# A change to a kernel

A Trainium2 kernel in raw Bass. Each change is traced through the code before it is run; then its result is given, and at the end why.

## The inputs

The reference program's inputs, by name, type and shape:

~~~text
x: float32 [2, 1024, 256]
ctx_1024: float32 [2, 77, 256]
g_xattn: float32 [1]
g_ffn: float32 [1]
L0_xattn_Wq: float32 [256, 256]
L0_xattn_bq: float32 [256]
L0_xattn_Wk: float32 [256, 256]
L0_xattn_bk: float32 [256]
L0_xattn_Wv: float32 [256, 256]
L0_xattn_bv: float32 [256]
L0_ffn_gamma: float32 [256]
L0_ffn_beta: float32 [256]
L0_ffn_router_w: float32 [8, 256]
L0_ffn_W1: float32 [8, 256, 1024]
L0_ffn_W2: float32 [8, 1024, 256]
~~~

## The kernel

This version passes the check below. Parts that the changes do not touch are left out, as marked.

~~~python
from contextlib import ExitStack
import concourse.bass as bass
from concourse import mybir
ALU = mybir.AluOpType
ACT = mybir.ActivationFunctionType
AX = mybir.AxisListType
F32, F16, BF16, I32 = mybir.dt.float32, mybir.dt.float16, mybir.dt.bfloat16, mybir.dt.int32
P = 128
B, S, D = 2, 1024, 256
C = 77
KD = D // P
NT = B * S // P
G = 4
NG = NT // G
E, H = 8, 1024
HC = H // P
TOP = 2
PAIRS = TOP * NT
TILES = (TOP * B * S + E * (P - 1)) // P
EPS = 1e-5
TEMP = 1.5
BETA = 1.0 / D ** 0.5
FILL = [[1], [2], [3], [4, 5], [6, 7]]
LATE_UPPER = [[8, 9, 10], [], [11], [12], [13], [14], [15]]
LATE_LOWER = [[8, 9], [10], [11], [12], [13], [14], [15]]
W_SCALE, X_SCALE, H_SCALE = 64.0, 16.0, 16.0
CHUNK = KD * H
NW = 2 * E
NSTAGE = 3
PEELED = len(LATE_LOWER)
STAGED = 10
WARM = [20, [0, 10, 0, 0], 10, 14, 0, 4, 4]
UNUSED = TOP * B * S
SURE = 37
BODY = 6
def gated_attention_moe(nc, x, ctx, g_x, g_f, wq, bq, wk, bk, wv, bv, gamma, beta, router, w1, w2, out):
    with ExitStack() as stack:
        def sb(name, shape, dt=F32):
            return stack.enter_context(nc.sbuf_tensor(name, shape, dt))
        def sem(name):
            return stack.enter_context(nc.semaphore(name))
        u_rows = nc.dram_tensor("u_rows", [B * S, D], F32, kind="Internal").ap()
        z_rows = nc.dram_tensor("z_rows", [B * S + P, D], F32, kind="Internal").ap()
        w_rows = nc.dram_tensor("w_rows", [UNUSED + P, 1], F32, kind="Internal").ap()
        ps = stack.enter_context(nc.psum_tensor("ps", [P, 8, 512], F32))
        w_hi = sb("w_hi", [P, NW * CHUNK], F16)
        w_lo = sb("w_lo", [P, NW * CHUNK], F16)
        stage = sb("stage", [P, NSTAGE, CHUNK])
        xs = sb("xs", [P, NT, D])
        arena = sb("arena", [P, 7168])
        def view(start, cols, dt=F32):
            return arena[:, start:start + cols].bitcast(dt) if dt != F32 else arena[:, start:start + cols]
        xT = view(1024, KD * 512).rearrange("p (k t) -> p k t", k=KD)
# ... lines 54 to 62 left out
        wqT = late_lo[:, 1536:2048].rearrange("p (m d) -> p m d", m=KD)
        ctx_sb = late_hi[:, 0:512].rearrange("p (b d) -> p b d", b=B)
        xn = [ap.rearrange("p (i d) -> p i d", i=G) for ap in (view(0, G * D), late_lo[:, 0:G * D])]
        rows = late_hi[:, 512:768]
        ctxT = late_hi[:, 768:768 + KD * B * C].rearrange("p (k c) -> p k c", k=KD)
        kT = late_hi[:, 1088:1088 + KD * B * C].rearrange("p (k c) -> p k c", k=KD)
        at_tile = view(0, PAIRS * TILES // 2, BF16).rearrange("p (k t a) -> p k t a", k=TOP, t=NT)
        coded = view(640, PAIRS * 2 * TILES // 2, BF16).rearrange("p (k t c a) -> p k t c a", k=TOP, t=NT, c=2)
        at_lane = view(1920, PAIRS * P // 2, BF16).rearrange("p (n b) -> p n b", n=PAIRS)
        tot = view(3968, E * NT).rearrange("p (e t) -> p e t", e=E)
        cum = view(4096, E * NT).rearrange("p (e t) -> p e t", e=E)
        pos = view(4224, NT * E).rearrange("p (t e) -> p t e", e=E)
        picked = view(4352, PAIRS * E).rearrange("p (k t e) -> p k t e", k=TOP, t=NT)
        ecmp = view(4608, TILES * E)[0:1].rearrange("p (a e) -> p a e", a=TILES)
        slot = view(4920, 3 * PAIRS).rearrange("p (n c) -> p n c", n=3)
        slot_i = view(5016, 3 * PAIRS, I32).rearrange("p (n c) -> p n c", n=3)
        code = view(5112, 2 * TILES).rearrange("p (n c) -> p n c", n=2)
        dstf = view(5190, 2 * TILES).rearrange("p (n c) -> p n c", n=2)
        slot_i2 = view(5308, TILES, I32)
        etab_f = view(5268, TILES)[0:1]
        ug = view(0, 3 * D).rearrange("p (s d) -> p s d", s=3)
        xf = view(768, D).rearrange("p (k t) -> p k t", k=KD)
        xh = view(1024, 3 * D // 2, F16).rearrange("p (s k t) -> p s k t", s=3, k=KD)
        xl = view(1408, 3 * D // 2, F16).rearrange("p (s k t) -> p s k t", s=3, k=KD)
        hh = view(1792, 3 * H // 2, F16).rearrange("p (s h) -> p s h", s=3)
        hl = view(3328, 3 * H // 2, F16).rearrange("p (s h) -> p s h", s=3)
        ys = view(4864, 3 * D).rearrange("p (s d) -> p s d", s=3)
        w1_here = xs[:].rearrange("p t d -> p (t d)").bitcast(F16).rearrange("p (b c n) -> p b c n", b=2, c=2)
        ident = sb("ident", [P, P])
        before = sb("before", [P, P], BF16)
        ones_b = sb("ones_b", [P, P], BF16)
        ones_f = sb("ones_f", [P, P])
        lane_no = sb("lane_no", [P, P], BF16)
        tile_no = sb("tile_no", [P, TILES])
        choice_lane = sb("choice_lane", [P, TOP])
        expert_no = sb("expert_no", [P, G, E])
        ttile_no = sb("ttile_no", [P, NT])
        unused_row = sb("unused_row", [P, TILES])
        expo = sb("expo", [P, G])
        vectors = sb("vectors", [P, D + 2 + B * C + E])
# ... lines 103 to 105 left out
        tg = sb("tg", [P, 2])
# ... lines 107 to 123 left out
        top = sb("top", [P, NT, E])
# ... lines 125 to 127 left out
        edge = sb("edge", [P, E + 1])
        ecnt = sb("ecnt", [P, 4, E])
        ecnt_i = sb("ecnt_i", [P, 2, E], I32)
        pair = sb("pair", [P, TILES], I32)
        src = sb("src", [P, TILES], I32)
        dst = sb("dst", [P, TILES], I32)
        slot_w = sb("slot_w", [P, 3])
        etab = sb("etab", [1, TILES + 1], I32)
        smx = sb("smx", [P, 2, NT])
        wts = sb("wts", [P, TOP, NT])
        x_in = [sem(f"x_in{g}") for g in range(NG)]
        rows_in, wq_in, wk_in, wv_in, vectors_in = (sem(n) for n in ("rows_in", "wq_in", "wk_in", "wv_in", "vectors_in"))
        x_biased = sem("x_biased")
# ... lines 141 to 150 left out
        warm_made, res_coded = sem("warm_made"), sem("res_coded")
        u_written = [sem(f"u_written{g}") for g in range(NG)]
        u_turned, uT_made = sem("u_turned"), sem("uT_made")
        logits_done, logits_read, ranked = sem("logits_done"), sem("logits_read"), sem("ranked")
        counted, coded_made, coded_out, index_made = (sem(n) for n in ("counted", "coded_made", "coded_out", "index_made"))
        res_made = sem("res_made")
        w_centred, w_exped = sem("w_centred"), sem("w_exped")
        at_tile_made, lanes_made, etab_made, codes_made = (
            sem(n) for n in ("at_tile_made", "lanes_made", "etab_made", "codes_made"))
        dve_step = sem("dve_step")
        gathered = [sem(f"gathered{s}") for s in range(3)]
        scattered = [sem(f"scattered{s}") for s in range(3)]
        uT_ready, xf_made, xh_made, x_ready = sem("uT_ready"), sem("xf_made"), sem("xh_made"), sem("x_ready")
        h_ready, silu_done = sem("h_ready"), sem("silu_done")
        hh_made, split_done = sem("hh_made"), sem("split_done")
        y_ready, y_out = sem("y_ready"), sem("y_out")
        z_written, weights_made, w_written, dst_made, all_added, out_written = (
            sem(n) for n in ("z_written", "weights_made", "w_written", "dst_made", "all_added", "out_written"))
        weighed = [sem(f"weighed{s}") for s in range(3)]
        w1_in = [sem(f"w1_in{b}") for b in range(2)]
        N_ROWS, N_VECTORS = 6, 3
        N_CONST = 10
        x_view = x.rearrange("b (p i) d -> b p i d", p=P)
        u_view = u_rows.rearrange("(p t) d -> p t d", p=P)
        def group(ap, g):
            return ap[g // 2, :, G * (g % 2):G * (g % 2) + G, :]
        def weight_source(n):
            e = n // 2
            if n % 2 == 0:
                return w1[e].rearrange("(k p) n -> p k n", p=P)
            return w2[e].rearrange("(c p) n -> p c n", p=P)
        def run_tiles(eng, engine, step, finish):
            for j in range(PEELED):
                step(j, j % BODY, j // 3, (j + 1) // 2)
            turns = (SURE - PEELED) // BODY
            with eng.Fori(0, turns) as i:
                for t in range(BODY):
                    step(i * BODY + (PEELED + t), (PEELED + t) % BODY, i * (BODY // 3) + (PEELED + t) // 3,
                         i * (BODY // 2) + (PEELED + t + 1) // 2)
            for j in range(PEELED + BODY * turns, SURE):
                step(j, j % BODY, j // 3, (j + 1) // 2)
            eng.wait_ge(etab_made, 1)
            with eng.If(tiles_used(engine) > SURE):
                for j in range(SURE, TILES):
                    step(j, j % BODY, j // 3, (j + 1) // 2)
                finish(TILES)
            with eng.Else():
                finish(SURE)
        def tiles_used(engine):
            return nc.values_load(etab[0:1, TILES:TILES + 1], engines=(engine,), min_val=0, max_val=TILES,
                                  skip_runtime_bounds_check_because="a count of tiles, which the shapes bound")
        def late(which, j):
            return which[j] if isinstance(j, int) and j < PEELED else []
        block = stack.enter_context(nc.Block())
        @block.sync
        def _(sp):
            def load_x(g):
                sp.dma_start(xs[:, G * g:G * g + G, :], group(x_view, g)).then_inc(x_in[g], 16)
            load_x(0)
            for w_sb, w, landed in ((wk_sb, wk, wk_in), (wq_sb, wq, wq_in), (wv_sb, wv, wv_in)):
                sp.dma_start(w_sb, w.rearrange("(k p) n -> p k n", p=P)).then_inc(landed, 16)
            load_x(1)
            for g in range(2, NG):
                load_x(g)
            def load_weights(n):
                if n >= NSTAGE:
                    if n > NSTAGE:
                        sp.wait_ge(w_hi_made, n - NSTAGE)
                    sp.wait_ge(w_lo_made, n - NSTAGE + 1)
                shape = "p (k n) -> p k n"
                sp.dma_start(stage[:, n % NSTAGE].rearrange(shape, k=KD if n % 2 == 0 else HC),
                             weight_source(n)).then_inc(w_in[n % NSTAGE], 16)
            def place(j):
                return nc.values_load(etab[0:1, bass.ds(j, 1)] if not isinstance(j, int) else etab[0:1, j:j + 1],
                                      engines=(mybir.EngineType.SP,), min_val=0, max_val=(E - 1) * 2 * CHUNK,
                                      skip_runtime_bounds_check_because="the table's entries are clamped to the experts")
            def fetch(j, phase, turn, copies):
                if isinstance(j, int) and j == 0:
                    return
                if isinstance(j, int):
                    sp.wait_ge(w_lo_made, 2 * min(j, E - 1) + 1)
                at, b = place(j), phase % 2
                if not isinstance(j, int) or j > 2:
                    sp.wait_ge(h_ready, j * 2 - 2)
                sp.dma_start(w1_here[:, b, 0], w_hi[:, bass.ds(at, CHUNK)]).then_inc(w1_in[b], 16)
                sp.dma_start(w1_here[:, b, 1], w_lo[:, bass.ds(at, CHUNK)]).then_inc(w1_in[b], 16)
                if isinstance(j, int) and STAGED + j < NW:
                    load_weights(STAGED + j)
            for n in range(STAGED + 1):
                load_weights(n)
            sp.wait_ge(etab_made, 1)
            sp.wait_ge(z_written, 32)
            run_tiles(sp, mybir.EngineType.SP, fetch, lambda n: None)
            sp.wait_ge(all_added, 1)
            for b in range(B):
                sp.dma_start(out[b].rearrange("(p i) d -> p i d", p=P),
                             z_rows[0:B * S].rearrange("(p b i) d -> b p i d", p=P, b=B)[b]).then_inc(out_written, 16)
            sp.wait_ge(out_written, 16 * B)
        @block.gpsimd
        def _(pool):
# ... lines 251 to 263 left out
            def power_x(g):
                pool.wait_ge(stats1, g + 1)
                pool.tensor_tensor(rstd1[:, g % 2], var1[:, g % 2], expo[:], ALU.pow).then_inc(pow1, 1)
                if g >= 2:
                    pool.wait_ge(pow1, g + 1)
                    pool.tensor_tensor(x_bias[:, g % 2], x_bias[:, g % 2], rstd1[:, g % 2], ALU.mult).then_inc(x_biased, 1)
            def power_x2(g):
                pool.wait_ge(stats2, g + 1)
                pool.tensor_tensor(rstd2[:, 0, g], var2[:, 0, g], expo[:], ALU.pow).then_inc(pow_chain, 1)
                pool.wait_ge(pow_chain, g + 1)
                pool.tensor_tensor(u_bias[:, g], less_mean[:, g], rstd2[:, 0, g], ALU.mult).then_inc(pow2, 1)
                pool.tensor_tensor(rstd2[:, 1, g], var2[:, 1, g], expo[:], ALU.pow).then_inc(pow3, 1)
            power_x(0)
            power_x(1)
            pool.memset(edge[:, 0:1], 0.0).then_inc(const_made, 1)
            pool.memset(before[:], 1.0).then_inc(const_chain, 1)
            pool.wait_ge(const_chain, 2)
            pool.affine_select(out=before[:], in_=before[:], compare_op=ALU.is_gt, fill=0.0, base=0,
                               pattern=[[1, P]], channel_multiplier=-1).then_inc(const_made, 1)
            def numbers(ap, pattern, base, channel):
                pool.iota(ap, pattern=pattern, base=base, channel_multiplier=channel,
                          allow_small_or_imprecise_dtypes=True).then_inc(const_made, 1)
# ... lines 286 to 295 left out
            for k in range(TOP):
                pool.wait_ge(at_tile_made, k + 1)
                pool.tensor_tensor(coded[:, k, :, 1], at_tile[:, k],
                                   ttile_no[:].unsqueeze(2).to_broadcast([P, NT, TILES]), ALU.mult).then_inc(codes_made, 1)
            def gather(j):
                col = min(j, TILES - 1)
                pool.indirect_dma_start(out=ug[:, j % 3], out_offset=None, in_=u_rows,
                                        in_offset=bass.IndirectOffsetOnAxis(ap=src[:, col:col + 1], axis=0)
                                        ).then_inc(gathered[j % 3], 16)
            for g in range(NG):
                pool.wait_ge(u_written[g], 16)
            pool.wait_ge(index_made, 1)
            for j in range(3):
                gather(j)
            def weigh(j):
                pool.indirect_dma_start(out=slot_w[:, j % 3:j % 3 + 1], out_offset=None, in_=w_rows,
                                        in_offset=bass.IndirectOffsetOnAxis(ap=pair[:, j:j + 1], axis=0)
                                        ).then_inc(weighed[j % 3], 16)
            pool.wait_ge(w_written, 32)
            for j in range(3):
                weigh(j)
            pool.wait_ge(z_written, 32)
            pool.wait_ge(dst_made, 1)
            def add_rows(j):
                pool.wait_ge(y_out, j + 1)
                if j > 0:
                    pool.wait_ge(scattered[(j - 1) % 3], 16 * ((j - 1) // 3 + 1))
                pool.indirect_dma_start(out=z_rows, out_offset=bass.IndirectOffsetOnAxis(ap=dst[:, j:j + 1], axis=0),
                                        in_=ys[:, j % 3], in_offset=None, compute_op=ALU.add).then_inc(scattered[j % 3], 16)
            pool.wait_ge(uT_ready, 1)
            gather(3)
            for j in range(SURE):
                if j + 4 < TILES:
                    pool.wait_ge(uT_ready, j + 2)
                    gather(j + 4)
                add_rows(j)
                if j + 3 < TILES:
                    weigh(j + 3)
            pool.wait_ge(etab_made, 1)
            with pool.If(tiles_used(mybir.EngineType.Pool) > SURE):
                pool.wait_ge(uT_ready, TILES - 2)
                gather(TILES)
                for j in range(SURE, TILES):
                    add_rows(j)
                pool.wait_ge(scattered[(TILES - 1) % 3], 16 * ((TILES - 1) // 3 + 1))
            with pool.Else():
                pool.wait_ge(scattered[(SURE - 1) % 3], 16 * ((SURE - 1) // 3 + 1))
                for j in range(SURE, TILES):
                    pool.wait_ge(gathered[j % 3], 16 * (j // 3 + 1))
                    pool.wait_ge(weighed[j % 3], 16 * (j // 3 + 1))
            pool.memset(edge[:, E:E + 1], 0.0).then_inc(all_added, 1)
        @block.scalar
        def _(act):
            def upper(n):
                act.wait_ge(w_in[n % NSTAGE], 16 * (n // NSTAGE + 1))
                act.activation(w_hi[:, n * CHUNK:(n + 1) * CHUNK], stage[:, n % NSTAGE], ACT.Copy,
                               scale=W_SCALE).then_inc(w_hi_made, 1)
            def copy(to, of):
                act.activation(to, of, ACT.Copy).then_inc(setup_copied, 1)
            def turned_x(g):
                act.wait_ge(x_turned, g + 1)
                for k in range(KD):
                    act.activation(xT[:, k], ps[:, k], ACT.Copy).then_inc(xT_made, 1)
            def load_rows(to, of):
                act.dma_start(to, of).then_inc(rows_in, 16)
# ... lines 361 to 382 left out
            for k in range(KD):
                act.activation(rg[:, k], cols[:, k, 4:12], ACT.Copy, scale=cols[:, k, 2:3]).then_inc(setup_copied, 1)
            act.activation(gb16[:], cols[:, :, 2:4], ACT.Copy, scale=X_SCALE).then_inc(setup_copied, 1)
            def norm_x(g):
                act.wait_ge(x_biased, g - 1)
                act.wait_ge(x_turned, g - 1)
                for i in range(G):
                    ins = act.activation(xn[g % 2][:, i], xs[:, G * g + i], ACT.Identity, bias=x_bias[:, g % 2, i:i + 1],
                                         scale=rstd1[:, g % 2, i:i + 1])
                ins.then_inc(xn_made, 1)
            def norm_u(g):
                act.wait_ge(pow2, g + 1)
                if g >= 2:
                    act.wait_ge(u_written[g - 2], 16)
                for i in range(G):
                    ins = act.activation(ub[:, g % 2, i], xs[:, G * g + i], ACT.Identity, bias=u_bias[:, g, i:i + 1],
                                         scale=rstd2[:, 0, g, i:i + 1])
                ins.then_inc(u_made, 1)
            def turned_u(g):
                act.wait_ge(u_made, g + 1)
                act.dma_start(u_view[:, G * g:G * g + G, :], ub[:, g % 2]).then_inc(u_written[g], 16)
                act.wait_ge(u_turned, g + 1)
                for k in range(KD):
                    act.activation(uT[:, k], ps[:, 6 + k], ACT.Copy).then_inc(uT_made, 1)
            for n in FILL[0]:
                upper(n)
            for t in range(NG):
                act.wait_ge(centred, t + 1)
                act.activation(pr[:, t % 2], pr[:, t % 2], ACT.Exp, scale=BETA).then_inc(exped, 1)
                if t == 0:
                    act.wait_ge(setup_pe, 5)
                    copy(v_sb[0:C], ps[0:C, 3])
                    act.activation(tg[:], ps[:, 5, 400:402], ACT.Tanh).then_inc(gates_made, 1)
                act.wait_ge(p_turned, t + 1)
                act.activation(pT[0:C], ps[0:C, 3], ACT.Copy).then_inc(pT_made, 1)
# ... lines 418 to 426 left out
                for n in FILL[t + 1][t >= 2:]:
                    upper(n)
                if t == 0:
                    norm_x(2)
            norm_u(NG - 1)
            turned_u(NG - 1)
            act.wait_ge(res_coded, 1)
            for t in range(NT):
                act.activation(xs[:, t], xs[:, t], ACT.Identity, bias=res_scale[:, 2, t // G, t % G:t % G + 1],
                               scale=res_scale[:, 1, t // G, t % G:t % G + 1]).then_inc(res_made, 1)
            act.wait_ge(res_made, NT)
            act.dma_start(z_rows[0:B * S].rearrange("(p t) d -> p t d", p=P), xs[:]).then_inc(z_written, 16)
            act.dma_start(z_rows[B * S:B * S + P], xs[:, 0]).then_inc(z_written, 16)
            for k in range(TOP):
                act.wait_ge(at_tile_made, k + 1)
                act.activation(coded[:, k, :, 0], at_tile[:, k], ACT.Copy, scale=choice_lane[:, k:k + 1]).then_inc(lanes_made, 1)
            act.wait_ge(w_centred, 1)
            act.activation(top[:], top[:], ACT.Exp, scale=1.0 / TEMP).then_inc(w_exped, 1)
            def step(j, phase, turn, copies):
                s = phase % 3
                for half in range(2):
                    act.wait_ge(h_ready, j * 2 + (half + 1))
                    if not isinstance(j, int) or j > 0:
                        act.wait_ge(split_done, j * 2 + (half - 1))
                    act.activation(ps[:, 2 + half], ps[:, half], ACT.Silu,
                                   scale=1.0 / (W_SCALE * X_SCALE)).then_inc(silu_done, 1)
                for half in range(2):
                    act.wait_ge(silu_done, j * 2 + (half + 1))
                    if not isinstance(j, int) or j > 2:
                        act.wait_ge(y_ready, j - 2)
                    act.activation(hh[:, s, 512 * half:512 * half + 512], ps[:, 2 + half], ACT.Copy,
                                   scale=H_SCALE).then_inc(hh_made, 1)
                for n in late(LATE_UPPER, j + 1):
                    upper(n)
            act.activation(small[:, 0, 0:1], edge[:, 0:1], ACT.Silu)
            act.wait_ge(weights_made, 1)
            act.dma_start(w_rows[0:UNUSED].rearrange("(k p t) o -> p k (t o)", k=TOP, p=P), wts[:]).then_inc(w_written, 16)
            act.dma_start(w_rows[UNUSED:UNUSED + P], edge[:, 0:1]).then_inc(w_written, 16)
            for n in late(LATE_UPPER, 0):
                upper(n)
            def finish(n):
                pass
            run_tiles(act, mybir.EngineType.Activation, step, finish)
        @block.vector
        def _(dve):
            steps = [0]
            def link(ins):
                steps[0] += 1
                ins.then_inc(dve_step, 1)
                dve.wait_ge(dve_step, steps[0])
            def lower(n):
                if n > 0:
                    dve.wait_ge(w_hi_made, n)
                dve.scalar_tensor_tensor(out=w_lo[:, n * CHUNK:(n + 1) * CHUNK], in0=stage[:, n % NSTAGE],
                                         scalar=W_SCALE, in1=w_hi[:, n * CHUNK:(n + 1) * CHUNK],
                                         op0=ALU.mult, op1=ALU.subtract).then_inc(w_lo_made, 1)
            def moments(g, which):
                for i in range(G):
# ... lines 485 to 489 left out
            def variance_x(g):
                dve.wait_ge(x_in[g], 16)
                moments(g, 0)
                dve.tensor_scalar(x_bias[:, g % 2], mv[:, 0, g % 2, :, 0], -1.0, None, ALU.mult)
                dve.tensor_scalar(var1[:, g % 2], mv[:, 0, g % 2, :, 1], EPS, None, ALU.add).then_inc(stats1, 1)
            def norm_x(g):
                if g == 1:
                    dve.wait_ge(setup_pe, 3)
                dve.wait_ge(pow1, g + 1)
                for i in range(G):
                    ins = dve.tensor_scalar(xn[g % 2][:, i], xs[:, G * g + i], mv[:, 0, g % 2, i, 0:1],
                                            rstd1[:, g % 2, i:i + 1], ALU.subtract, ALU.mult)
                ins.then_inc(xn_made, 1)
            def centre(g):
                dve.wait_ge(scored, g + 1)
                scores = ps[:, 2, 0:G * C].rearrange("p (i c) -> p i c", i=G)
                link(dve.tensor_reduce(small[:, 0], scores, AX.X, ALU.max))
                dve.tensor_tensor(pr[:, g % 2], scores, small[:, 0].unsqueeze(2).to_broadcast([P, G, C]),
                                  ALU.subtract).then_inc(centred, 1)
# ... lines 509 to 527 left out
            def read_logits(g):
                dve.wait_ge(logits_done, g + 1)
                dve.tensor_copy(lg[:], ps[:, 7, 0:G * E].rearrange("p (i e) -> p i e", i=G)).then_inc(logits_read, 1)
            def choose(g):
                own = slice(G * g, G * g + G)
                dve.wait_ge(logits_read, g + 1)
                for i in range(G):
                    ins = dve.max(top[:, G * g + i], lg[:, i])
                link(ins)
                for i in range(G):
                    ins = dve.max_index(top_no[:, G * g + i], top[:, G * g + i], lg[:, i])
                link(ins)
                for k in range(TOP):
                    ins = dve.tensor_tensor(sel[:, k, own], expert_no[:],
                                            top_no[:, own, k:k + 1].to_broadcast([P, G, E]), ALU.is_equal)
                link(ins)
                dve.tensor_tensor(sel_sum[:, G * E * g:G * E * (g + 1)].rearrange("p (i e) -> p i e", i=G),
                                  sel[:, 0, own], sel[:, 1, own], ALU.add).then_inc(ranked, 1)
            variance_x(0)
            variance_x(1)
# ... lines 548 to 570 left out
            dve.tensor_scalar(res_scale[:, 1], res_scale[:, 0], 1.0, None, ALU.add)
            dve.tensor_tensor(res_scale[:, 2], res_scale[:, 0], less_mean[:], ALU.mult).then_inc(res_coded, 1)
            for n in FILL[NG]:
                lower(n)
            read_logits(NG - 1)
            choose(NG - 1)
            for g in (NG - 2, NG - 1):
                dve.wait_ge(u_written[g], 16)
            dve.wait_ge(counted, 1)
            link(dve.tensor_copy(tot, ps[:, 7, NT * E:2 * NT * E].rearrange("p (t e) -> p e t", e=E)))
            flat = "p e t -> p (e t)"
            link(dve.tensor_tensor_scan(cum.rearrange(flat), ones_f[:], tot.rearrange(flat), 0.0, ALU.mult, ALU.add))
            link(dve.tensor_copy(edge[:, 1:E + 1], cum[:, :, NT - 1]))
            link(dve.tensor_tensor(ecnt[:, 0], edge[:, 1:E + 1], edge[:, 0:E], ALU.subtract))
            link(dve.tensor_scalar(ecnt_i[:, 0], ecnt[:, 0], float(P - 1), None, ALU.add))
# ... lines 586 to 592 left out
            link(dve.tensor_tensor(cum, cum, ecnt[:, 3].unsqueeze(2).to_broadcast([P, E, NT]), ALU.add))
            link(dve.tensor_tensor(pos, ps[:, 7, 0:NT * E].rearrange("p (t e) -> p t e", e=E),
                                   cum.rearrange("p e t -> p t e"), ALU.add))
            for k in range(TOP):
                ins = dve.tensor_tensor(picked[:, k], sel[:, k], pos, ALU.mult)
            link(ins)
            link(dve.tensor_reduce(slot[:, 0], picked.rearrange("p k t e -> p (k t) e"), AX.X, ALU.add))
            link(dve.tensor_copy(slot_i[:, 0], slot[:, 0]))
            dve.tensor_scalar(slot_i[:, 1], slot_i[:, 0], 7, None, ALU.arith_shift_right)
            link(dve.tensor_scalar(slot_i[:, 2], slot_i[:, 0], P - 1, None, ALU.bitwise_and))
            link(dve.tensor_copy(slot[:, 1:3], slot_i[:, 1:3]))
            tile_of = slot[:, 1].rearrange("p (k t) -> p k t", k=TOP)
            for k in range(TOP):
                ins = dve.tensor_tensor(at_tile[:, k], tile_no[:].unsqueeze(1).to_broadcast([P, NT, TILES]),
                                        tile_of[:, k].unsqueeze(2).to_broadcast([P, NT, TILES]), ALU.is_equal)
                ins.then_inc(at_tile_made, 1)
            for n in range(PAIRS):
                ins = dve.tensor_scalar(at_lane[:, n], lane_no[:], slot[:, 2, n:n + 1], None, ALU.is_equal)
                if n % 8 == 7:
                    ins.then_inc(coded_made, 1)
            dve.wait_ge(coded_out, 1)
            link(dve.tensor_copy(code.rearrange("p c a -> p (c a)"), ps[:, 7, 256:256 + 2 * TILES]))
            dve.scalar_tensor_tensor(out=dstf[:, 0], in0=code[:, 0], scalar=0.0, in1=unused_row[:], op0=ALU.is_equal, op1=ALU.mult)
            link(dve.scalar_tensor_tensor(out=dstf[:, 1], in0=code[:, 0], scalar=float(NT), in1=code[:, 1],
                                          op0=ALU.mult, op1=ALU.add))
            link(dve.scalar_tensor_tensor(out=pair[:], in0=dstf[:, 1], scalar=float(-NT), in1=dstf[:, 0],
                                          op0=ALU.add, op1=ALU.add))
            dve.tensor_scalar(src[:], pair[:], B * S - 1, None, ALU.bitwise_and).then_inc(index_made, 1)
            link(dve.tensor_scalar(slot_i2, pair[:], 12, 11, ALU.arith_shift_right, ALU.arith_shift_left))
            dve.wait_ge(index_made, 1)
            dve.tensor_tensor(dst[:], src[:], slot_i2, ALU.add).then_inc(dst_made, 1)
            dve.tensor_tensor(ecmp, tile_no[0:1].unsqueeze(2).to_broadcast([1, TILES, E]),
                              ecnt[0:1, 2].unsqueeze(1).to_broadcast([1, TILES, E]), ALU.is_ge).then_inc(dve_step, 1)
            steps[0] += 1
            dve.wait_ge(dve_step, steps[0])
            link(dve.tensor_reduce(etab_f, ecmp, AX.X, ALU.add))
            dve.tensor_copy(etab[:, TILES:TILES + 1], ecnt[0:1, 2, E - 1:E])
            dve.tensor_scalar(etab[:, 0:TILES], etab_f, float(E - 1), float(2 * CHUNK), ALU.min, ALU.mult).then_inc(etab_made, 1)
            link(dve.tensor_copy(smx[:, 0], top[:, :, 0]))
            dve.tensor_tensor(top[:], top[:], smx[:, 0].unsqueeze(2).to_broadcast([P, NT, E]), ALU.subtract).then_inc(w_centred, 1)
            dve.wait_ge(w_exped, 1)
            link(dve.tensor_reduce(smx[:, 1], top[:], AX.X, ALU.add))
            link(dve.reciprocal(smx[:, 0], smx[:, 1]))
            link(dve.tensor_scalar(smx[:, 1], smx[:, 0], tg[:, 1:2], 1.0 / (W_SCALE * H_SCALE), ALU.mult, ALU.mult))
            for k in range(TOP):
                ins = dve.tensor_tensor(wts[:, k], top[:, :, k], smx[:, 1], ALU.mult)
            ins.then_inc(weights_made, 1)
            def prepare(j, s):
                dve.wait_ge(uT_ready, j + 1)
                for k in range(KD):
                    ins = dve.tensor_scalar(xf[:, k], ps[:, 6, k * P:(k + 1) * P], gb16[:, k, 0:1], gb16[:, k, 1:2],
                                            ALU.mult, ALU.add)
                ins.then_inc(xf_made, 1)
                dve.wait_ge(xf_made, j + 1)
                dve.tensor_copy(xh[:, s], xf).then_inc(xh_made, 1)
                dve.wait_ge(xh_made, j + 1)
                dve.tensor_tensor(xl[:, s], xf, xh[:, s], ALU.subtract).then_inc(x_ready, 1)
            def evacuate(j, s, turn):
                dve.wait_ge(y_ready, j + 1)
                if not isinstance(turn, int) or turn > 0:
                    dve.wait_ge(scattered[s], turn * 16)
                dve.wait_ge(weighed[s], turn * 16 + 16)
                dve.tensor_scalar(ys[:, s], ps[:, 7, 0:D], slot_w[:, s:s + 1], None, ALU.mult).then_inc(y_out, 1)
            def lower_hidden(j, s):
                for half in range(2):
                    part = slice(512 * half, 512 * half + 512)
                    dve.wait_ge(hh_made, j * 2 + (half + 1))
                    dve.scalar_tensor_tensor(out=hl[:, s, part], in0=ps[:, 2 + half], scalar=H_SCALE, in1=hh[:, s, part],
                                             op0=ALU.mult, op1=ALU.subtract).then_inc(split_done, 1)
            def step(j, phase, turn, copies):
                s = phase % 3
                if not isinstance(j, int) or j > 1:
                    evacuate(j - 2, (s + 1) % 3, turn - (s < 2))
                prepare(j + 1, (s + 1) % 3)
                lower_hidden(j, s)
                for n in late(LATE_LOWER, j):
                    lower(n)
            prepare(0, 0)
            def finish(n):
                evacuate(n - 2, (n - 2) % 3, (n - 2) // 3)
                evacuate(n - 1, (n - 1) % 3, (n - 1) // 3)
            run_tiles(dve, mybir.EngineType.DVE, step, finish)
        @block.tensor
        def _(pe):
            def keep_warm(times, bank):
                for _ in range(times):
                    pe.matmul(ps[:, bank].rearrange("p (n q) -> p n q", n=4), ones_b[:],
                              ones_b[:].unsqueeze(1).to_broadcast([P, 4, P]), start=True, stop=True)
# ... lines 681 to 721 left out
            def turn_p(g):
                pe.wait_ge(exped, g + 1)
                for i in range(G):
                    ins = pe.transpose(ps[0:C, 3, i * P:(i + 1) * P], pr[:, g % 2, i], ident[:])
                ins.then_inc(p_turned, 1)
# ... lines 727 to 805 left out
            def turn_rows(j, s, turn):
                pe.wait_ge(gathered[s], (turn + 1) * 16)
                if not isinstance(j, int) or j > 0:
                    pe.wait_ge(x_ready, j)
                for k in range(KD):
                    ins = pe.transpose(ps[:, 6, k * P:(k + 1) * P], ug[:, s, k * P:(k + 1) * P], ident[:])
                ins.then_inc(uT_ready, 1)
# ... lines 813 to 831 left out
            def back(j, s, at):
                pe.wait_ge(split_done, j * 2 + 2)
                if j_of(j) is not None:
                    pe.wait_ge(w_lo_made, 2 * min(j, E - 1) + 2)
                if not isinstance(j, int) or j > 0:
                    pe.wait_ge(y_out, j)
                o = ps[:, 7, 0:D]
                for c in range(HC):
                    part = bass.ds(at + (CHUNK + c * D), D)
                    hi, lo = hh[:, s, c * P:(c + 1) * P], hl[:, s, c * P:(c + 1) * P]
                    pe.matmul(o, hi, w_hi[:, part], start=(c == 0), stop=False)
                    pe.matmul(o, hi, w_lo[:, part], start=False, stop=False)
                    ins = pe.matmul(o, lo, w_hi[:, part], start=False, stop=(c == HC - 1))
                ins.then_inc(y_ready, 1)
            def j_of(j):
                return j if isinstance(j, int) else None
            def place(j):
                return nc.values_load(etab[0:1, bass.ds(j, 1)] if not isinstance(j, int) else etab[0:1, j:j + 1],
                                      engines=(mybir.EngineType.PE,), min_val=0, max_val=(E - 1) * 2 * CHUNK,
                                      skip_runtime_bounds_check_because="the table's entries are clamped to the experts")
            known = {}
            def step(j, phase, turn, copies):
                s = phase % 3
                turn_rows(j + 1, (s + 1) % 3, turn + (s == 2))
                if j_of(j) is None and s == PEELED % 3:
                    pe.wait_ge(w_lo_made, NW)
                if (j_of(j) is None and s == PEELED % 3) or (j_of(j) is not None and j > PEELED):
                    known["last"] = place(j - 1)
                at = place(j)
                hidden(j, s, phase % 2, copies)
                if j_of(j) != 0:
                    back(j - 1, (s + 2) % 3, known["last"])
                known["last"] = at
            keep_warm(WARM[3], 0)
            pe.wait_ge(etab_made, 1)
            turn_rows(0, 0, 0)
            keep_warm(WARM[5], 0)
            def finish(n):
                back(n - 1, (n - 1) % 3, place(n - 1))
            run_tiles(pe, mybir.EngineType.PE, step, finish)
_INS = ["x", "ctx_1024", "g_xattn", "g_ffn", "L0_xattn_Wq", "L0_xattn_bq", "L0_xattn_Wk", "L0_xattn_bk",
        "L0_xattn_Wv", "L0_xattn_bv", "L0_ffn_gamma", "L0_ffn_beta", "L0_ffn_router_w", "L0_ffn_W1", "L0_ffn_W2"]
def kernel(**inputs):
    import numpy as _np
# ... lines 876 to 880 left out
    for name in _INS:
        a = _np.ascontiguousarray(inputs[name])
        arrays[f"in_{name}"] = a
        args.append(nc.dram_tensor(f"in_{name}", a.shape, _mybir.dt.from_np(a.dtype), kind="ExternalInput").ap())
    out = nc.dram_tensor("out_0", (B, S, D), F32, kind="ExternalOutput").ap()
# ... lines 886 to 889 left out
~~~

## The check

Each version is built for the chip and then run in the instruction-level simulator with its race detector on. The run must end, and the outputs must be finite and agree with the reference within bounds. A version can fail by a data race, a semaphore race, a deadlock, NaN or inf, wrong values, a read of memory that it has not written, or a refusal by the build. The simulator fills memory that was never written with NaN and refuses most reads of bytes that still belong to an earlier tile. The race detector takes semaphore waits and drains, with what follows from them, as order. Queue order serves between TensorE's matmuls and transposes, except in the row-tile case below; on another engine it does not order a compute instruction's write after an earlier compute instruction's read, whatever the distance. It also counts as data races, when nothing orders them, two engines on one PSUM bank and 32-partition quadrant, reads included; two matmuls from different row tiles of one tiling mode into one bank and quadrant; and two Pool instructions in which different Q7 cores both read or both write the same 16 partitions, the cores being counted from each operand's start partition. A wait on an engine's compute instruction covers its earlier compute instructions. Most reads of SBUF or PSUM bytes last written under another tensor's name are refused, padding included.

## Change 1, to the kernel above

~~~diff
--- before.py
+++ after.py
@@ -21,7 +21,8 @@
 TEMP = 1.5
 BETA = 1.0 / D ** 0.5
 FILL = [[1], [2], [3], [4, 5], [6, 7]]
-LATE_UPPER = [[8, 9, 10], [], [11], [12], [13], [14], [15]]
+ROUTING_UPPER = [8, 9, 10]
+LATE_UPPER = [[], [], [11], [12], [13], [14], [15]]
 LATE_LOWER = [[8, 9], [10], [11], [12], [13], [14], [15]]
 W_SCALE, X_SCALE, H_SCALE = 64.0, 16.0, 16.0
 CHUNK = KD * H
@@ -31,6 +32,7 @@
 STAGED = 10
 WARM = [20, [0, 10, 0, 0], 10, 14, 0, 4, 4]
 UNUSED = TOP * B * S
+PIECES = 3
 SURE = 37
 BODY = 6
 def gated_attention_moe(nc, x, ctx, g_x, g_f, wq, bq, wk, bk, wv, bv, gamma, beta, router, w1, w2, out):
@@ -41,7 +43,6 @@
             return stack.enter_context(nc.semaphore(name))
         u_rows = nc.dram_tensor("u_rows", [B * S, D], F32, kind="Internal").ap()
         z_rows = nc.dram_tensor("z_rows", [B * S + P, D], F32, kind="Internal").ap()
-        w_rows = nc.dram_tensor("w_rows", [UNUSED + P, 1], F32, kind="Internal").ap()
         ps = stack.enter_context(nc.psum_tensor("ps", [P, 8, 512], F32))
         w_hi = sb("w_hi", [P, NW * CHUNK], F16)
         w_lo = sb("w_lo", [P, NW * CHUNK], F16)
@@ -66,20 +67,24 @@
         rows = late_hi[:, 512:768]
         ctxT = late_hi[:, 768:768 + KD * B * C].rearrange("p (k c) -> p k c", k=KD)
         kT = late_hi[:, 1088:1088 + KD * B * C].rearrange("p (k c) -> p k c", k=KD)
-        at_tile = view(0, PAIRS * TILES // 2, BF16).rearrange("p (k t a) -> p k t a", k=TOP, t=NT)
         coded = view(640, PAIRS * 2 * TILES // 2, BF16).rearrange("p (k t c a) -> p k t c a", k=TOP, t=NT, c=2)
         at_lane = view(1920, PAIRS * P // 2, BF16).rearrange("p (n b) -> p n b", n=PAIRS)
         tot = view(3968, E * NT).rearrange("p (e t) -> p e t", e=E)
         cum = view(4096, E * NT).rearrange("p (e t) -> p e t", e=E)
         pos = view(4224, NT * E).rearrange("p (t e) -> p t e", e=E)
         picked = view(4352, PAIRS * E).rearrange("p (k t e) -> p k t e", k=TOP, t=NT)
-        ecmp = view(4608, TILES * E)[0:1].rearrange("p (a e) -> p a e", a=TILES)
-        slot = view(4920, 3 * PAIRS).rearrange("p (n c) -> p n c", n=3)
-        slot_i = view(5016, 3 * PAIRS, I32).rearrange("p (n c) -> p n c", n=3)
-        code = view(5112, 2 * TILES).rearrange("p (n c) -> p n c", n=2)
-        dstf = view(5190, 2 * TILES).rearrange("p (n c) -> p n c", n=2)
-        slot_i2 = view(5308, TILES, I32)
-        etab_f = view(5268, TILES)[0:1]
+        at_tile = view(4608, PAIRS * TILES // 2, BF16).rearrange("p (k t a) -> p k t a", k=TOP, t=NT)
+        heavy = view(5232, PAIRS * PIECES * TILES // 2, BF16).rearrange("p (k t c a) -> p k t c a", k=TOP, t=NT, c=PIECES)
+        slot = view(6900, PAIRS)
+        slot_i = view(6932, 3 * PAIRS, I32).rearrange("p (n c) -> p n c", n=3)
+        slot_b = view(7028, PAIRS, BF16).rearrange("p (n c) -> p n c", n=2)
+        code = view(800, 2 * TILES).rearrange("p (n c) -> p n c", n=2)
+        dstf = view(880, 2 * TILES).rearrange("p (n c) -> p n c", n=2)
+        etab_f = view(960, TILES)[0:1]
+        slot_i2 = view(1000, TILES, I32)
+        part_w = view(7104, PIECES * PAIRS // 2, BF16).rearrange("p (c k t) -> p c k t", c=PIECES, k=TOP)
+        slot_w = view(5640, TILES)
+        ecmp = view(1040, TILES * E)[0:1].rearrange("p (a e) -> p a e", a=TILES)
         ug = view(0, 3 * D).rearrange("p (s d) -> p s d", s=3)
         xf = view(768, D).rearrange("p (k t) -> p k t", k=KD)
         xh = view(1024, 3 * D // 2, F16).rearrange("p (s k t) -> p s k t", s=3, k=KD)
@@ -93,7 +98,7 @@
         ones_b = sb("ones_b", [P, P], BF16)
         ones_f = sb("ones_f", [P, P])
         lane_no = sb("lane_no", [P, P], BF16)
-        tile_no = sb("tile_no", [P, TILES])
+        tile_no = sb("tile_no", [P, TILES], BF16)
         choice_lane = sb("choice_lane", [P, TOP])
         expert_no = sb("expert_no", [P, G, E])
         ttile_no = sb("ttile_no", [P, NT])
@@ -131,7 +136,6 @@
         pair = sb("pair", [P, TILES], I32)
         src = sb("src", [P, TILES], I32)
         dst = sb("dst", [P, TILES], I32)
-        slot_w = sb("slot_w", [P, 3])
         etab = sb("etab", [1, TILES + 1], I32)
         smx = sb("smx", [P, 2, NT])
         wts = sb("wts", [P, TOP, NT])
@@ -154,7 +158,9 @@
         logits_done, logits_read, ranked = sem("logits_done"), sem("logits_read"), sem("ranked")
         counted, coded_made, coded_out, index_made = (sem(n) for n in ("counted", "coded_made", "coded_out", "index_made"))
         res_made = sem("res_made")
-        w_centred, w_exped = sem("w_centred"), sem("w_exped")
+        w_centred, w_exped, w_scaled, w_chain = sem("w_centred"), sem("w_exped"), sem("w_scaled"), sem("w_chain")
+        parts_made, heavy_made, heavy_out = (
+            sem(n) for n in ("parts_made", "heavy_made", "heavy_out"))
         at_tile_made, lanes_made, etab_made, codes_made = (
             sem(n) for n in ("at_tile_made", "lanes_made", "etab_made", "codes_made"))
         dve_step = sem("dve_step")
@@ -164,9 +170,8 @@
         h_ready, silu_done = sem("h_ready"), sem("silu_done")
         hh_made, split_done = sem("hh_made"), sem("split_done")
         y_ready, y_out = sem("y_ready"), sem("y_out")
-        z_written, weights_made, w_written, dst_made, all_added, out_written = (
-            sem(n) for n in ("z_written", "weights_made", "w_written", "dst_made", "all_added", "out_written"))
-        weighed = [sem(f"weighed{s}") for s in range(3)]
+        z_written, dst_made, all_added, out_written = (
+            sem(n) for n in ("z_written", "dst_made", "all_added", "out_written"))
         w1_in = [sem(f"w1_in{b}") for b in range(2)]
         N_ROWS, N_VECTORS = 6, 3
         N_CONST = 10
@@ -201,6 +206,10 @@
                                   skip_runtime_bounds_check_because="a count of tiles, which the shapes bound")
         def late(which, j):
             return which[j] if isinstance(j, int) and j < PEELED else []
+        def spread_weights(eng, k, c):
+            return eng.tensor_tensor(heavy[:, k, :, c], at_tile[:, k],
+                                     part_w[:, c, k].unsqueeze(2).to_broadcast([P, NT, TILES]),
+                                     ALU.mult).then_inc(heavy_made, 1)
         block = stack.enter_context(nc.Block())
         @block.sync
         def _(sp):
@@ -302,18 +311,29 @@
                 pool.indirect_dma_start(out=ug[:, j % 3], out_offset=None, in_=u_rows,
                                         in_offset=bass.IndirectOffsetOnAxis(ap=src[:, col:col + 1], axis=0)
                                         ).then_inc(gathered[j % 3], 16)
+            def chain(ins, n):
+                ins.then_inc(w_chain, 1)
+                pool.wait_ge(w_chain, n)
+            pool.wait_ge(w_scaled, 1)
+            for k in range(TOP):
+                ins = pool.tensor_tensor(wts[:, k], top[:, :, k], smx[:, 1], ALU.mult)
+            chain(ins, 1)
+            for c in range(PIECES):
+                ins = pool.tensor_copy(part_w[:, c], wts[:])
+                if c + 1 < PIECES:
+                    chain(ins, 2 * c + 2)
+                    chain(pool.tensor_tensor(wts[:], wts[:], part_w[:, c], ALU.subtract), 2 * c + 3)
+            ins.then_inc(parts_made, 1)
+            pool.wait_ge(parts_made, 1)
+            for c in range(PIECES):
+                spread_weights(pool, 0, c)
             for g in range(NG):
                 pool.wait_ge(u_written[g], 16)
             pool.wait_ge(index_made, 1)
             for j in range(3):
                 gather(j)
-            def weigh(j):
-                pool.indirect_dma_start(out=slot_w[:, j % 3:j % 3 + 1], out_offset=None, in_=w_rows,
-                                        in_offset=bass.IndirectOffsetOnAxis(ap=pair[:, j:j + 1], axis=0)
-                                        ).then_inc(weighed[j % 3], 16)
-            pool.wait_ge(w_written, 32)
-            for j in range(3):
-                weigh(j)
+            pool.wait_ge(uT_ready, 1)
+            gather(3)
             pool.wait_ge(z_written, 32)
             pool.wait_ge(dst_made, 1)
             def add_rows(j):
@@ -322,15 +342,11 @@
                     pool.wait_ge(scattered[(j - 1) % 3], 16 * ((j - 1) // 3 + 1))
                 pool.indirect_dma_start(out=z_rows, out_offset=bass.IndirectOffsetOnAxis(ap=dst[:, j:j + 1], axis=0),
                                         in_=ys[:, j % 3], in_offset=None, compute_op=ALU.add).then_inc(scattered[j % 3], 16)
-            pool.wait_ge(uT_ready, 1)
-            gather(3)
             for j in range(SURE):
                 if j + 4 < TILES:
                     pool.wait_ge(uT_ready, j + 2)
                     gather(j + 4)
                 add_rows(j)
-                if j + 3 < TILES:
-                    weigh(j + 3)
             pool.wait_ge(etab_made, 1)
             with pool.If(tiles_used(mybir.EngineType.Pool) > SURE):
                 pool.wait_ge(uT_ready, TILES - 2)
@@ -342,7 +358,6 @@
                 pool.wait_ge(scattered[(SURE - 1) % 3], 16 * ((SURE - 1) // 3 + 1))
                 for j in range(SURE, TILES):
                     pool.wait_ge(gathered[j % 3], 16 * (j // 3 + 1))
-                    pool.wait_ge(weighed[j % 3], 16 * (j // 3 + 1))
             pool.memset(edge[:, E:E + 1], 0.0).then_inc(all_added, 1)
         @block.scalar
         def _(act):
@@ -430,6 +445,8 @@
                     norm_x(2)
             norm_u(NG - 1)
             turned_u(NG - 1)
+            act.wait_ge(w_centred, 1)
+            act.activation(top[:], top[:], ACT.Exp, scale=1.0 / TEMP).then_inc(w_exped, 1)
             act.wait_ge(res_coded, 1)
             for t in range(NT):
                 act.activation(xs[:, t], xs[:, t], ACT.Identity, bias=res_scale[:, 2, t // G, t % G:t % G + 1],
@@ -440,8 +457,8 @@
             for k in range(TOP):
                 act.wait_ge(at_tile_made, k + 1)
                 act.activation(coded[:, k, :, 0], at_tile[:, k], ACT.Copy, scale=choice_lane[:, k:k + 1]).then_inc(lanes_made, 1)
-            act.wait_ge(w_centred, 1)
-            act.activation(top[:], top[:], ACT.Exp, scale=1.0 / TEMP).then_inc(w_exped, 1)
+            for n in ROUTING_UPPER:
+                upper(n)
             def step(j, phase, turn, copies):
                 s = phase % 3
                 for half in range(2):
@@ -459,9 +476,6 @@
                 for n in late(LATE_UPPER, j + 1):
                     upper(n)
             act.activation(small[:, 0, 0:1], edge[:, 0:1], ACT.Silu)
-            act.wait_ge(weights_made, 1)
-            act.dma_start(w_rows[0:UNUSED].rearrange("(k p t) o -> p k (t o)", k=TOP, p=P), wts[:]).then_inc(w_written, 16)
-            act.dma_start(w_rows[UNUSED:UNUSED + P], edge[:, 0:1]).then_inc(w_written, 16)
             for n in late(LATE_UPPER, 0):
                 upper(n)
             def finish(n):
@@ -576,6 +590,9 @@
             choose(NG - 1)
             for g in (NG - 2, NG - 1):
                 dve.wait_ge(u_written[g], 16)
+            link(dve.tensor_copy(smx[:, 0], top[:, :, 0]))
+            dve.tensor_tensor(top[:], top[:], smx[:, 0].unsqueeze(2).to_broadcast([P, NT, E]),
+                              ALU.subtract).then_inc(w_centred, 1)
             dve.wait_ge(counted, 1)
             link(dve.tensor_copy(tot, ps[:, 7, NT * E:2 * NT * E].rearrange("p (t e) -> p e t", e=E)))
             flat = "p e t -> p (e t)"
@@ -596,20 +613,27 @@
             for k in range(TOP):
                 ins = dve.tensor_tensor(picked[:, k], sel[:, k], pos, ALU.mult)
             link(ins)
-            link(dve.tensor_reduce(slot[:, 0], picked.rearrange("p k t e -> p (k t) e"), AX.X, ALU.add))
-            link(dve.tensor_copy(slot_i[:, 0], slot[:, 0]))
+            link(dve.tensor_reduce(slot, picked.rearrange("p k t e -> p (k t) e"), AX.X, ALU.add))
+            link(dve.tensor_copy(slot_i[:, 0], slot))
             dve.tensor_scalar(slot_i[:, 1], slot_i[:, 0], 7, None, ALU.arith_shift_right)
             link(dve.tensor_scalar(slot_i[:, 2], slot_i[:, 0], P - 1, None, ALU.bitwise_and))
-            link(dve.tensor_copy(slot[:, 1:3], slot_i[:, 1:3]))
-            tile_of = slot[:, 1].rearrange("p (k t) -> p k t", k=TOP)
+            link(dve.tensor_copy(slot_b, slot_i[:, 1:3]))
+            tile_of = slot_b[:, 0].rearrange("p (k t) -> p k t", k=TOP)
+            lane_of = slot_b[:, 1]
             for k in range(TOP):
                 ins = dve.tensor_tensor(at_tile[:, k], tile_no[:].unsqueeze(1).to_broadcast([P, NT, TILES]),
                                         tile_of[:, k].unsqueeze(2).to_broadcast([P, NT, TILES]), ALU.is_equal)
                 ins.then_inc(at_tile_made, 1)
-            for n in range(PAIRS):
-                ins = dve.tensor_scalar(at_lane[:, n], lane_no[:], slot[:, 2, n:n + 1], None, ALU.is_equal)
-                if n % 8 == 7:
-                    ins.then_inc(coded_made, 1)
+            for n in range(0, PAIRS, 8):
+                dve.tensor_tensor(at_lane[:, n:n + 8], lane_no[:].unsqueeze(1).to_broadcast([P, 8, P]),
+                                  lane_of[:, n:n + 8].unsqueeze(2).to_broadcast([P, 8, P]),
+                                  ALU.is_equal).then_inc(coded_made, 1)
+                if n == 8:
+                    dve.wait_ge(w_exped, 1)
+                    link(dve.tensor_reduce(smx[:, 1], top[:], AX.X, ALU.add))
+                    link(dve.reciprocal(smx[:, 0], smx[:, 1]))
+                    dve.tensor_scalar(smx[:, 1], smx[:, 0], tg[:, 1:2], 1.0 / (W_SCALE * H_SCALE),
+                                      ALU.mult, ALU.mult).then_inc(w_scaled, 1)
             dve.wait_ge(coded_out, 1)
             link(dve.tensor_copy(code.rearrange("p c a -> p (c a)"), ps[:, 7, 256:256 + 2 * TILES]))
             dve.scalar_tensor_tensor(out=dstf[:, 0], in0=code[:, 0], scalar=0.0, in1=unused_row[:], op0=ALU.is_equal, op1=ALU.mult)
@@ -628,15 +652,9 @@
             link(dve.tensor_reduce(etab_f, ecmp, AX.X, ALU.add))
             dve.tensor_copy(etab[:, TILES:TILES + 1], ecnt[0:1, 2, E - 1:E])
             dve.tensor_scalar(etab[:, 0:TILES], etab_f, float(E - 1), float(2 * CHUNK), ALU.min, ALU.mult).then_inc(etab_made, 1)
-            link(dve.tensor_copy(smx[:, 0], top[:, :, 0]))
-            dve.tensor_tensor(top[:], top[:], smx[:, 0].unsqueeze(2).to_broadcast([P, NT, E]), ALU.subtract).then_inc(w_centred, 1)
-            dve.wait_ge(w_exped, 1)
-            link(dve.tensor_reduce(smx[:, 1], top[:], AX.X, ALU.add))
-            link(dve.reciprocal(smx[:, 0], smx[:, 1]))
-            link(dve.tensor_scalar(smx[:, 1], smx[:, 0], tg[:, 1:2], 1.0 / (W_SCALE * H_SCALE), ALU.mult, ALU.mult))
-            for k in range(TOP):
-                ins = dve.tensor_tensor(wts[:, k], top[:, :, k], smx[:, 1], ALU.mult)
-            ins.then_inc(weights_made, 1)
+            dve.wait_ge(parts_made, 1)
+            for c in range(PIECES):
+                spread_weights(dve, 1, c)
             def prepare(j, s):
                 dve.wait_ge(uT_ready, j + 1)
                 for k in range(KD):
@@ -651,8 +669,8 @@
                 dve.wait_ge(y_ready, j + 1)
                 if not isinstance(turn, int) or turn > 0:
                     dve.wait_ge(scattered[s], turn * 16)
-                dve.wait_ge(weighed[s], turn * 16 + 16)
-                dve.tensor_scalar(ys[:, s], ps[:, 7, 0:D], slot_w[:, s:s + 1], None, ALU.mult).then_inc(y_out, 1)
+                weight = slot_w[:, j:j + 1] if isinstance(j, int) else slot_w[:, bass.ds(j, 1)]
+                dve.tensor_scalar(ys[:, s], ps[:, 7, 0:D], weight, None, ALU.mult).then_inc(y_out, 1)
             def lower_hidden(j, s):
                 for half in range(2):
                     part = slice(512 * half, 512 * half + 512)
@@ -668,6 +686,10 @@
                 for n in late(LATE_LOWER, j):
                     lower(n)
             prepare(0, 0)
+            dve.wait_ge(heavy_out, 1)
+            link(dve.tensor_copy(slot_w, ps[:, 5, 2 * TILES:3 * TILES]))
+            for c in (1, 0):
+                link(dve.tensor_tensor(slot_w, ps[:, 5, c * TILES:(c + 1) * TILES], slot_w, ALU.add))
             def finish(n):
                 evacuate(n - 2, (n - 2) % 3, (n - 2) // 3)
                 evacuate(n - 1, (n - 1) % 3, (n - 1) // 3)
@@ -866,6 +888,12 @@
             pe.wait_ge(etab_made, 1)
             turn_rows(0, 0, 0)
             keep_warm(WARM[5], 0)
+            pe.wait_ge(heavy_made, TOP * PIECES)
+            for n in range(PAIRS):
+                ins = pe.matmul(ps[:, 5, 0:PIECES * TILES], at_lane[:, n],
+                                heavy[:, n // NT, n % NT].rearrange("p c a -> p (c a)"),
+                                start=(n == 0), stop=(n == PAIRS - 1))
+            ins.then_inc(heavy_out, 1)
             def finish(n):
                 back(n - 1, (n - 1) % 3, place(n - 1))
             run_tiles(pe, mybir.EngineType.PE, step, finish)
~~~

### Trace

1. Hunks in order.
   - Constants: uppers 8, 9, 10 move from `LATE_UPPER[0]` to `ROUTING_UPPER`; `PIECES = 3`.
   - `w_rows`, `weighed`, `w_written`, `weights_made` and the old `slot_w` tensor go.
   - Arena views move: `at_tile`, `slot*`, `code`, `dstf`, `etab_f`, `slot_i2`, `ecmp`; new `heavy`, `slot_b`, `part_w`, `slot_w`.
   - `tile_no` becomes BF16.
   - New semaphores: `w_scaled`, `w_chain`, `parts_made`, `heavy_made`, `heavy_out`.
   - Pool: weights, three pieces, half of `heavy`; `gather(3)` moves up; `weigh` goes.
   - ACT: Exp moves up; uppers 8 to 10 move up; `w_rows` DMAs go.
   - DVE: centring and softmax move up; `at_lane` in blocks of 8; the other half of `heavy`; `slot_w` from PSUM bank 5; a per-tile weight column.
   - PE: 32 matmuls into bank 5.

2. Arena map, in fp32 columns, with TILES = 5112 // 128 = 39 and PAIRS = 32.
   - `coded` 640–1888, `at_lane` 1920–3968, `picked` to 4608, `at_tile` 4608–5232.
   - `heavy` 5232–7104: k=0 takes 5232–6168, k=1 takes 6168–7104. `part_w` 7104–7152, inside 7168.
   - `slot` 6900–6932, `slot_i` to 7028, `slot_b` to 7060: all under `heavy` k=1.
   - `code` 800–878, `dstf` 880–958, `etab_f` 960–999, `slot_i2` 1000–1039, `ecmp` 1040–1352: all under `coded`.
   - `slot_w` 5640–5679: under `heavy` k=0, just above `ys` (4864–5632).
   Each overlap needs an order, tested below.

3. Can Pool's half of `heavy` destroy `slot_b` while DVE builds `at_lane`? Pool writes only k=0, which ends at 6168, and `slot` starts at 6900. DVE writes k=1 after `dve.wait_ge(coded_out, 1)`. `coded_made` still gets four increments, at n = 0, 8, 16, 24. PE's wait on them is in lines left out; its product reads all 32 lanes, so `coded_out` follows the last `at_lane` write. That wait covers the reads of `slot_b`, and the earlier `slot` and `slot_i` reads are linked.

4. Do `code` and its neighbours overwrite `coded` too soon? Their first write follows `coded_out`, after PE's reads. `prepare(0, 0)` later writes `xf` at 768–1024 and `xh` from 1024, over DVE's scratch. It waits `uT_ready` ≥ 1, which PE raises after `etab_made`. That increment covers the reads of `dstf`, `slot_i2`, `ecmp` and `etab_f`. The gathers into `ug` (0–768) follow `index_made`, hence `coded_out`. All ordered.

5. What lived at 5348–7152 before routing? The views at lines 54 to 62 are left out. DVE waits `u_written[2]`, `u_written[3]` and `counted` before the first slot write, and ACT's `norm_u` took `u_written[0]` and `[1]`. Pool's heavy writes follow `w_scaled`, itself after these. The printed waits cover attention's use.

6. Is the softmax safe where it now sits? `choose` links `max_index`, so reads of `top` end before the subtract. `smx[:, 0]` is linked. ACT raises `w_exped` after `w_centred`; DVE waits it at n == 8, reduces, links, takes the reciprocal, links, then writes `smx[:, 1]` and raises `w_scaled`. Rewriting `smx[:, 0]` follows the subtract through `w_centred` and `w_exped`. `tg` came from an earlier ACT instruction, which `w_exped` covers. The order holds.

7. Pool chain: wts → 1; c=0 copy → 2, subtract → 3; c=1 copy → 4, subtract → 5; c=2 copy raises `parts_made`. Each waits on its own count, so the in-place subtract cannot pass the copy that reads `wts`. The Trainium skill on GPSIMD says a core works its own 16 partitions and that completion gates only what waits; all operands start at partition 0, so no cores cross. Pool touches no PSUM. Three bf16 residues carry about 24 bits.

8. `heavy_made` is raised by Pool three times and DVE three times. Could one wait be met by a different mixture? Its only wait is for `TOP * PIECES` = 6, which needs every increment.

9. Does anything wait in a circle? Pool finishes `codes_made` before waiting `w_scaled`; DVE reaches n == 8 needing ACT's Exp, which ACT issues before any `at_tile_made` wait. DVE's `parts_made` wait needs only `w_scaled`. Pool's gathers need `index_made`, already raised by DVE ahead of that wait. PE takes `turn_rows(0)`, then six `heavy_made`, then raises `heavy_out`; DVE wrote its half before `prepare(0, 0)`. Early `gather(3)` needs `uT_ready` 1, independent of `add_rows`. Uppers 8 to 10 need loads up to 10, whose `w_lo_made` ≥ 8 is met by lower 7 in `FILL[4]`. No cycle.

10. Do early uppers overwrite live `late_hi` data? They follow `at_tile_made`, thus `counted`, after attention's reads. Their issue order stays 8, 9, 10, 11, so the `w_hi_made` counts keep their meaning.

11. Product: out[b, c·39+a] sums `at_lane[p, n, b]` times `heavy`, with n // 16 = k and n % 16 = t matching the pair order. N = 117 fits one bank; start at n = 0 and stop at n = 31 make one group. The skill's PSUM page says the first matmul clears the bank's bits, so the old values in columns 0–116 do not enter. Empty lanes get 0, replacing the former zero row. BF16 holds 0–38 and 0–127 exactly, so `tile_no` and `slot_b` compare correctly.

12. Bank 5 readers: DVE copies columns 78–117, then adds 39–78 and 0–39, each with one PSUM input, linked. ACT's gate read precedes `w_exped`. Meanwhile PE goes to `turn_rows(1)` on bank 6 and to hidden, whose results ACT reads in banks 0 and 1; ACT writes 2 and 3. `hidden` is left out, so any further bank there is not shown.

13. `slot_w` overwrites `heavy` k=0 only after `heavy_out`; `ys` stops at 5632, so the weights survive to tile 38. `hh` and `hl` overwrite `at_lane`, but ACT waits `h_ready`, behind the heavy matmuls; the skill says matmuls complete in program order. In the loop the column is j-2, starting 5, 6, 7; `finish` reads up to 38. The register offset in a scalar operand is the one builder question; no printed rule forbids it.

14. Removed waits: `weighed` guarded the old three-column buffer, and the new one is written once, linked. The `Else` branch loses its matching wait. The riskiest new access is `slot_w` over `heavy`, closed by `dve.wait_ge(heavy_out, 1)`. No fault is established; a pass is forecast, with hidden's banks and the dynamic scalar column as the remaining doubt.

Verdict before the run: it passes the check (chance of passing: 80 in 100).

### Result

The version passed the check.

## Why change 1 passed

A near version failed with a data race:

~~~text
RaceCondition: Single-core race (core 0)
READ(arena) without proper synchronization with prior op WRITE(arena) which is DVE instruction #262, but this READ is only synchronized with DVE instructions through #259.
Prior Instruction I-1638 : DVE TensorScalarPtr wait:S[hh_made]>=6 out=[dt.float16@arena_set+9216:[[14336, 128], [1, 512]]] in=[dt.float32@ps_set+1536:[[4096, 128], [1, 512]], 16, dt.float16@arena_set+6144:[[14336, 128], [1, 512]]] op0=AluOpType.mult reverse0=False op1=AluOpType.subtract reverse1=False apply_transpose=False is_tensor_scalar_addr=False is_scalar_tensor_tensor=True is_tensor_tensor_scan=False negate_second_output=False  update:S[split_done]++1
[cut]
~~~

From that version to this one:

~~~diff
--- before.py
+++ after.py
@@ -84,5 +84,5 @@
         slot_i2 = view(1000, TILES, I32)
         part_w = view(7104, PIECES * PAIRS // 2, BF16).rearrange("p (c k t) -> p c k t", c=PIECES, k=TOP)
-        slot_w = view(4608, TILES)
+        slot_w = view(5640, TILES)
         ecmp = view(1040, TILES * E)[0:1].rearrange("p (a e) -> p a e", a=TILES)
         ug = view(0, 3 * D).rearrange("p (s d) -> p s d", s=3)
~~~

The place that could most easily break is `slot_w`, since every tile reads it in `evacuate` while `lower_hidden` rewrites `hl` and `evacuate` rewrites `ys`. `hl = view(3328, 3 * H // 2, F16)` covers columns 3328 to 4864 and `ys = view(4864, 3 * D)` covers 4864 to 5632. `slot_w = view(5640, TILES)` takes 5640 to 5679, clear of both. What it does overlap is `heavy` with k = 0 (5232 to 6168), and `dve.wait_ge(heavy_out, 1)` puts its first write after the last matmul that reads there.

The near version had 4608. The message's write, `float16@arena_set+9216`, is column 4608: `hl` slot 2, second half, at `hh_made` 6, so j = 2. It overwrites the first 39 columns of that half, which held the weights. The message cuts off the reader; likely it is the next `evacuate`, for tile 1, reading `slot_w` with its waits reaching DVE only through #259. Counting back from #262, #259 fits `prepare`'s `xh` copy.

The deciding rule comes from the check and the message, and the Trainium skill's VectorE page agrees that the DRAIN after each op does not make a read after a write on that engine safe. A wait there would not restore the lost weights. A chip was not run.

The trace in hindsight. Step 13 decided it, with step 2's map. It gave `ys` as stopping at 5632 and `slot_w` needing `heavy_out`; both hold. It never computed the end of `hl`, 4864, the neighbour that the near version hit, so "so the weights survive to tile 38" was argued from `ys` alone. Step 14 is false in "written once, linked": there are three linked writes, one `tensor_copy` and two adds. Steps 3, 5, 10 and 12 rest on left-out lines (PE's wait on `coded_made`, the attention views, `late_hi`, `hidden`). The pass settles, for the build and simulator, the register-offset scalar column of step 13 and bank 5 beside `hidden`.

To carry over. When a per-tile scratch buffer becomes one table held for the whole loop inside a shared arena, compute the end of every buffer the loop rewrites, each slot and half included, and check that the table lies outside them all as well as after the last reader of what it replaces.
